# A change to a kernel

A Trainium2 kernel in raw Bass for eight cores. Each change is traced through the code before it is run; then its result is given, and at the end why.

## The inputs

The reference program's inputs, by name, type and shape, before any split over the cores:

~~~text
x: float32 [8, 1024, 128]
adj: int32 [1024, 1024]
L0_gnn_Wq: float32 [128, 128]
L0_gnn_bq: float32 [128]
L0_gnn_Wk: float32 [128, 128]
L0_gnn_bk: float32 [128]
L0_gnn_Wv: float32 [128, 128]
L0_gnn_bv: float32 [128]
L0_gnn_Wo: float32 [128, 128]
L0_gnn_bo: float32 [128]
L0_gnn_gamma: float32 [128]
L0_gnn_beta: float32 [128]
L1_gnn_W: float32 [128, 128]
L1_gnn_a: float32 [256, 1]
L2_gnn_wq: float32 [128, 128]
L2_gnn_bq: float32 [128]
L2_gnn_wk: float32 [128, 128]
L2_gnn_bk: float32 [128]
L2_gnn_wv: float32 [128, 128]
L2_gnn_bv: float32 [128]
L2_gnn_wo: float32 [128, 128]
L2_gnn_bo: float32 [128]
L3_gnn_W: float32 [8, 128, 16]
L3_gnn_a_src: float32 [8, 16]
L3_gnn_a_dst: float32 [8, 16]
L3_gnn_beta_tilde: float32 []
L3_gnn_W_out: float32 [128, 128]
~~~

## The kernel

This version passes the check below. Parts that the changes do not touch are left out, as marked.

~~~python
from contextlib import ExitStack
import numpy as np
import concourse.bass as bass
from concourse import mybir
F32 = mybir.dt.float32
F32R = mybir.dt.float32r
BF16 = mybir.dt.bfloat16
I32 = mybir.dt.int32
ACT = mybir.ActivationFunctionType
ALU = mybir.AluOpType
AX = mybir.AxisListType
P = 128
B, N, D = 8, 1024, 128
T = N // P
HALF = 512
NH = N // HALF
H0, DH0 = 4, 32
H3, DH3 = 8, 16
SLOT3 = 32
SCALE = 1.0 / float(np.sqrt(DH0))
E_HI, E_LO = float(np.exp(10.0)), float(np.exp(-10.0))
BIG = 1e38
FLOOR = -1e30
ALPHA = 0.2
# ... lines 25 to 27 left out
RING = 6
# ... lines 29 to 35 left out
EDGES_EARLY = 5
UNITS2 = T * H0
EARLY_HEADS = 1
WARM = 4
# ... lines 40 to 45 stand in the diff
G0_DONE = 13
FACTORS_SPREAD = (2, 3, 0, 1, 7, 4, 5, 6)
ROW_TILE = 32
FACTORS_KEPT = (3, 7, 2, 6)
# ... lines 50 to 60 left out
WQ, WK, WV, WO = 0, 1, 2, 3
# ... lines 62 to 67 left out
SQUARE = len(MATRICES)
BV0, BO0, GAMMA, BETA, BV2, BO2, A1, _, A3_SRC, A3_DST = range(10)
SIGNALS = (
    "x_in0 x_in1 weights0_in weights_in rows_in x_stored "
    "consts biased "
    "mask0_ready edge_relu amax_t cap_ready mask1_ready "
    "amax_tr amax_row amax_b adjf "
    "beta_e beta_ready wa_ready "
    "g_ready edge_ready maskN_ready v3_zero "
    "dve_link act_link pool_link "
    "k_psum q_psum k0_ready q0_ready k_hi q_hi k_split q_split stack_psum k_stacked q_stacked "
# ... lines 79 to 86 stand in the diff
class Links:
    def __init__(self, eng, sem):
        self.eng, self.sem, self.n = eng, sem, 0
    def __call__(self, ins):
# ... lines 91 to 93 left out
def blocks(ap):
    return ap.rearrange("p (t d) -> p t d", d=P)
def spread(ap, n):
    return ap.unsqueeze(2).broadcast_to((ap.shape[0], ap.shape[1], n))
def repeat(ap, n):
    return ap.unsqueeze(1).broadcast_to((ap.shape[0], n, ap.shape[1]))
def build(nc, a, out):
    with ExitStack() as ctx:
        def sb(name, shape, dt=F32):
            return ctx.enter_context(nc.sbuf_tensor(name, shape, dt))
        def sem(name):
            return ctx.enter_context(nc.semaphore(name))
        edge = sb("edge", [P, T, N])
        mask1 = sb("mask1", [P, T, N], BF16)
        maskB = sb("maskB", [P, T, N], BF16)
        wT = sb("wT", [P, SQUARE, P])
        w1 = sb("w1", [P, P + 1])
        w3 = sb("w3", [P, P + H3])
        w3s = sb("w3s", [P, H3])
        w3w = sb("w3w", [P, 2, P])
# ... lines 114 to 116 left out
        ident = sb("ident", [P, P])
        ones = sb("ones", [P, P])
        beta3 = sb("beta3", [P, 4])
        identB = sb("identB", [P, P], BF16)
        onesB = sb("onesB", [P, 1], BF16)
# ... lines 122 to 126 left out
        xs = sb("xs", [P, N])
        hn = sb("hn", [P, N])
        hT = sb("hT", [P, N])
        vn = sb("vn", [P, N])
        ring = sb("ring", [P, RING, N])
        pair = sb("pair", [P, 2, N])
        tA, tB, tC = (sb(n, [P, N]) for n in ("tA", "tB", "tC"))
        pT = [tA[:], tC[:], xin[:], pair[:, 0, :], pair[:, 1, :], tB[:], hn[:], hT[:]]
        mask_free = maskB[:].rearrange("p t n -> p (t n)").bitcast(F32)
        fac3 = {3: pair[:, 0, :], 7: pair[:, 1, :], 6: xin[:], 2: mask_free[:, 0:N]}
        empty_row = mask_free[0:1, N:2 * N]
        scratch = pair[:, 1, :]
        cn3 = hn[:]
        v3 = sb("v3", [P, T, H3, SLOT3])
# ... lines 141 to 146 stand in the diff
        dm1, c1, d1, rz1 = (small1[:, i, :] for i in range(4))
        v1 = pair[:].rearrange("p a (t c) -> p (a t) c", c=256)
# ... lines 149 to 157 stand in the diff
        dm3, c3, d3, nc3 = (t.rearrange("p (t h) -> p t h", h=H3) for t in (dm3, c3, d3, nc3))
        rz3 = rz3.rearrange("p (g w) -> p g w", g=2)
        with nc.sbuf_tensor("kq0", [P, 2, N], F32) as kq0:
            k0T, q0T = kq0[:, 0, :], kq0[:, 1, :]
        with (nc.sbuf_tensor("parts", [P, 4, N], F32R) as parts,
              nc.sbuf_tensor("stacks", [P, 2 * H0, N], F32R) as stacks):
# ... lines 164 to 169 stand in the diff
        acc = ctx.enter_context(nc.psum_tensor("acc", [P, NH, HALF], F32))
        def slot0(u):
            return (u if u < O0_AT else u + 1) % 3
        slot = [psum[:, i, :] for i in range(3)]
        def cap(u):
            return pair[:, 0, CAPPED.index(u) % 2 * HALF:(CAPPED.index(u) % 2 + 1) * HALF]
        def stack_at(i, h, of_q):
# ... lines 177 to 182 stand in the diff
            if k in by_gpsimd(n):
                return pool_ring3[POOL_ORDER.index((n, k)) % len(pool_ring3)]
            return ring3[VECTOR_ORDER.index((n, k)) % len(ring3)]
        sums3 = acc[:].rearrange("p i c -> p (i c)")
        sums3_nat = [slot[0], slot[1]]
        sums1 = [slot[2].rearrange("p (t c) -> p t c", c=256), acc[:].rearrange("p i (t c) -> p (i t) c", c=256)]
        hx = hn[:]
# ... lines 190 to 192 left out
        S = {name: sem(name) for name in SIGNALS.split()}
# ... lines 194 to 197 left out
        def _(sp):
# ... lines 199 to 201 left out
            sp.dma_start(wT[:, 0:4, :], a["matrices"][:, 0:4, :]).then_inc(S["weights0_in"], 16)
# ... lines 203 to 205 left out
            sp.dma_start(wT[:, 4:SQUARE, :], a["matrices"][:, 4:SQUARE, :]).then_inc(S["weights_in"], 16)
            sp.dma_start(w1[:, 0:P], a["L1_gnn_W"]).then_inc(S["weights_in"], 16)
            sp.dma_start(w3[:, 0:P], a["L3_gnn_W"]).then_inc(S["weights_in"], 16)
            sp.dma_start(beta3[:, 0:1], a["L3_gnn_beta_tilde"].broadcast_to((P, 1))).then_inc(S["weights_in"], 16)
# ... lines 210 to 214 left out
            for i in range(NH):
                cs = slice(i * HALF, (i + 1) * HALF)
                sp.wait_ge(S["x_done"], i + 1)
                sp.dma_start(out[:, cs], xs[:, cs]).then_inc(S["x_stored"], 16)
            sp.wait_ge(S["x_stored"], NH * 16)
        n_weights = 16 * 4
        @block.gpsimd
        def _(pool):
            link = Links(pool, S["pool_link"])
# ... lines 224 to 238 stand in the diff
            link(pool.memset(pick_q[:].bitcast(F32), 0.0))
            pool.tensor_copy(identB[:], ident[:])
            for picked, at in ((pick_k, 1), (pick_k, 3), (pick_q, 2), (pick_q, 3)):
                last = pool.tensor_copy(picked[:, :, at, :], ident[:].rearrange("p (h f) -> p h f", h=H0))
            last.then_inc(S["consts"], 1)
            for i in range(2):
                inverse_deviation(i)
            pool.wait_ge(S["hT_psum"], 2)
# ... lines 247 to 249 left out
            pool.tensor_tensor(blocks(xin[:]), blocks(xin[:]), repeat(rows[:, BETA, :], T),
                               ALU.add).then_inc(S["biased"], 1)
# ... lines 252 to 259 left out
            for m in range(CHUNKS0):
# ... lines 261 to 265 left out
                if m % T and m < CHUNKS0 - 1:
# ... lines 267 to 270 left out
                    pool.tensor_tensor(ctx0[:, half], ctx0[:, half], part0[:, m % 2, :],
                                       ALU.add).then_inc(S["ctx0_added"], 1)
# ... lines 273 to 276 left out
            pool.wait_ge(S["h_ready"], 4)
            for c in range(T):
                if c == 1:
                    for i in range(2):
                        inverse_deviation(i)
                    pool.wait_ge(S["h_ready"], 6)
# ... lines 283 to 297 stand in the diff
                    tile = tile3(n, k)
                    pool.wait_ge(S["t3_ready"], POOL_ORDER.index((n, k)) + 1)
                    pool.tensor_tensor(tile, tile, edge[:, n % T, :], ALU.mult).then_inc(S["p3_pool"], 1)
        @block.tensor
        def _(pe):
            mm = nc.tensor.matmul
            def transpose_blocks(dst, src):
# ... lines 305 to 307 left out
            def transpose_half(dst, src, i):
                for t in range(i * T // 2, (i + 1) * T // 2):
                    last = nc.tensor.transpose(dst[:, t * P:(t + 1) * P], src[:, t * P:(t + 1) * P], ident[:])
                return last
            def keep_clock(dst, products):
                for _ in range(products):
                    mm(dst, ident[:], ident[:], start=True, stop=True)
# ... lines 315 to 320 stand in the diff
                          start=True, stop=True)
            def project_rows(dst, lhs, w, i):
                for t in range(i * T // 2, (i + 1) * T // 2):
                    last = mm(dst[:, t * P:(t + 1) * P], lhs[:, t * P:(t + 1) * P], w, start=True, stop=True)
                return last
# ... lines 326 to 329 left out
            def stack_heads(i, heads=range(H0)):
                cs = slice(i * HALF, (i + 1) * HALF)
                for s in range(2 * heads[0], 2 * heads[-1] + 2):
                    h, of_q = s // 2, s % 2
                    picked, shift = ((pick_k, 1), (pick_q, 2))[of_q]
# ... lines 335 to 340 left out
                    dst = stack_at(i, h, of_q)
                    mm(dst, flat[:, shift * DH0:shift * DH0 + P], parts[:, 0, cs], start=True, stop=False)
                    mm(dst, flat[:, 0:P], parts[:, 1, cs], start=False, stop=True).then_inc(S["stack_psum"], 1)
            def first_projections():
# ... lines 345 to 347 left out
                for i in range(NH):
                    pe.wait_ge(S["hT_ready"], i + 1)
# ... lines 350 to 353 left out
            def queries_keys():
                for i in range(NH):
# ... lines 356 to 358 left out
                    project_T(2, slot[0], wT[:, 4 + WK, :], i).then_inc(S["k_psum"], 1)
# ... lines 360 to 365 left out
            def layer0():
                def scores(n):
# ... lines 368 to 373 left out
                    dst = [slot[slot0(2 * n + h // 2)][:, h % 2 * HALF:(h % 2 + 1) * HALF] for h in range(H0)]
# ... lines 375 to 386 left out
                def values(m):
                    c = m % T
                    pe.wait_ge(S["p0_ready"], 2 * m + 2)
                    if m == 0:
                        pe.wait_ge(S["v_ready"], 1)
                    for k, read, done in ((1, "z0_read", "z0_done"), (0, "ctx0_read", "pv0_done")):
                        if m >= 1:
                            pe.wait_ge(S[read], m)
                        for h in range(H0):
                            lhs = vn[:, c * P + h * DH0:c * P + (h + 1) * DH0] if k == 0 else ones[:, 0:DH0]
                            last = mm(acc[h * DH0:(h + 1) * DH0, k, :], lhs,
                                      ring[:, (2 * m + h // 2) % RING, (h % 2) * HALF:(h % 2 + 1) * HALF],
                                      start=True, stop=True)
                        last.then_inc(S[done], 1)
# ... lines 401 to 414 left out
                late = range(T // 2, T)
# ... lines 416 to 429 left out
            def layer1():
                sums = acc[:].rearrange("p i c -> p (i c)")
                def values(i):
                    for t in range(i * T // 2, (i + 1) * T // 2):
                        last = mm(psum[:, t // 4, t % 4 * 256:t % 4 * 256 + P + 1], hT[:, t * P:(t + 1) * P], w1[:],
                                  start=True, stop=True)
                    return last
                for i in range(2):
                    h_transposed(1, i, sums)
                    if i == 0:
                        pe.wait_ge(S["amax_t"], 1)
                        nc.tensor.transpose(slot[1][0:1, 0:P], amax[:, 0:1], ident[:]).then_inc(S["amax_tr"], 1)
                        pe.wait_ge(S["wa_ready"], 1)
                    project_T(1, sums, wa1[:, 1:2].broadcast_to((P, P)), i).then_inc(S["d1_psum"], 1)
                    project_T(1, slot[2], wa1[:, 0:1].broadcast_to((P, P)), i).then_inc(S["s1_psum"], 1)
                    if i == 0:
                        pe.wait_ge(S["o0_read"], NH)
# ... lines 447 to 467 left out
            def layer2():
                def scores(w):
                    blk, h = w // H0, w % H0
                    if w >= 2:
                        pe.wait_ge(S["nm2_ready"], w - 1)
                    for i in range(NH):
                        cs = slice(i * HALF, (i + 1) * HALF)
                        last = mm(slot[1 - w % 2][:, cs], qs[:, h, blk * P:(blk + 1) * P], ks[:, h, cs],
                                  start=True, stop=True)
                    last.then_inc(S["s2_ready"], 1)
# ... lines 478 to 494 stand in the diff
                    if part == H0 - 1:
                        last.then_inc(S["pv2_done"], 1)
                pe.wait_ge(S["k_stacked"], stacked(1, H0 - 1))
# ... lines 498 to 503 stand in the diff
                    if w >= T_LAG:
# ... lines 505 to 548 stand in the diff
                    return mm(dst[i], ident[rs, at:at + 1].broadcast_to((ROW_TILE, P)), tB[rs, cs],
                              start=True, stop=True)
                def row_factors(heads, dsts):
                    for at, (h, dst) in enumerate(zip(heads, dsts)):
                        for i in range(NH):
                            last = row_factor(h, dst, i, (2 * at + i) % 4)
# ... lines 555 to 557 left out
                pe.wait_ge(S["r3_ready"], NH)
# ... lines 559 to 564 left out
                for n in range(CHUNKS3):
# ... lines 566 to 570 left out
                    if n == G0_DONE:
                        pe.wait_ge(S["o3_ready"], 1)
                        pe.wait_ge(S["p3_ready"], VECTOR_ORDER.index((CHUNKS3 - 1, 0)) + 1)
                        transpose_blocks(sums3_nat[0], tA).then_inc(S["on3_psum"], 1)
# ... lines 575 to 612 left out
        def _(act):
            link = Links(act, S["act_link"])
            go = nc.scalar.activation
# ... lines 616 to 620 left out
            def h_transposed(layer, halves=range(2), at=0):
                for i in halves:
                    act.wait_ge(S["hT_psum"], 2 * layer + i + 1)
                    cs = slice(i * HALF, (i + 1) * HALF)
                    src = acc[:, i, :] if layer == 1 else slot[at][:, cs]
                    go(hT[:, cs], src, ACT.Relu, accum_out=hsum[:, i:i + 1]).then_inc(S["hT_ready"], 1)
# ... lines 627 to 645 left out
            def layer0():
# ... lines 647 to 651 left out
                def inverse_sums(m):
                    act.wait_ge(S["z0_done"], m + 1)
                    if m >= 2:
                        act.wait_ge(S["ctx0_read"], m - 1)
                    go(rzs[:, m % 2, :], acc[:, 1, :], ACT.Ln).then_inc(S["z0_read"], 1)
                    act.wait_ge(S["z0_read"], m + 1)
                    go(rzs[:, m % 2, :], rzs[:, m % 2, :], ACT.Exp, scale=-1.0).then_inc(S["rz0_ready"], 1)
# ... lines 659 to 671 left out
            def edge_powers(chunks):
                for c in chunks:
                    act.wait_ge(S["mask1_ready"], c + 1)
                    link(go(edge[:, c, :], edge[:, c, :], ACT.Ln, scale=amax[:, 3:4], bias=amax[:, 4:5]))
                    go(edge[:, c, :], edge[:, c, :], ACT.Exp, scale=beta3[:, 2:3]).then_inc(S["g_ready"], 1)
            def layer1():
                act.wait_ge(S["s1_shifted"], 1)
                go(tB[:, 0:HALF], tA[:, 0:HALF], ACT.Exp, scale=-(1 - ALPHA)).then_inc(S["r1_ready"], 1)
                act.wait_ge(S["dm1_ready"], 1)
                go(c1, dm1, ACT.Exp, scale=1 - ALPHA)
                go(d1, dm1, ACT.Exp, scale=ALPHA).then_inc(S["c1_ready"], 1)
                act.wait_ge(S["s1_shifted"], 2)
                go(tB[:, HALF:N], tA[:, HALF:N], ACT.Exp, scale=-(1 - ALPHA)).then_inc(S["r1_ready"], 1)
                view = psum[:, 0:2, :].rearrange("p s (k c) -> p (s k) c", c=256)
                act.wait_ge(S["c1_ready"], 1)
                for c in range(T):
                    go(v1[:, c, 0:P], view[:, c, 0:P], ACT.Copy, scale=d1[:, c:c + 1]).then_inc(S["v1_ready"], 1)
# ... lines 689 to 691 left out
                def negative(i):
                    cs = slice(i * HALF, (i + 1) * HALF)
                    act.wait_ge(S["neg1_ready"], i + 1)
                    go(tC[:, cs], tC[:, cs], ACT.Exp).then_inc(S["e1_ready"], 1)
# ... lines 696 to 704 left out
            def layer2():
                def weights(w):
                    act.wait_ge(S["nm2_ready"], w + 1)
                    go(ring[:, w % RING, :], ring[:, w % RING, :], ACT.Exp, scale=-1.0,
                       bias=nm2[:, w:w + 1], accum_out=z2[:, w:w + 1]).then_inc(S["p2_ready"], 1)
                def copy_odd(w):
# ... lines 711 to 741 stand in the diff
                accs = acc[:].rearrange("p i c -> p (i c)")
                act.wait_ge(S["nc3_ready"], 1)
                keep_factors(3, accs)
                for n in range(CHUNKS3):
                    g, c = n // T, n % T
                    for k in by_gpsimd(n):
                        h = 4 * g + k
                        before = POOL_ORDER.index((n, k)) - len(pool_ring3)
                        if before >= 0:
                            act.wait_ge(S["pv3_done"], POOL_ORDER[before][0] + 1)
                        act.wait_ge(S["fac3_ready"], FACTORS_KEPT.index(h) + 1)
                        tile = tile3(n, k)
                        link(go(tile, fac3[h], ACT.Relu, bias=nc3[:, c, h:h + 1]))
                        go(tile, tile, ACT.Identity, bias=c3[:, c, h:h + 1]).then_inc(S["t3_ready"], 1)
                    if n == 1:
                        keep_factors(7, accs)
                        act.wait_ge(S["p3_ready"], VECTOR_ORDER.index((1, 2)) + 1)
                        keep_factors(2, slot[2])
                    if n == T:
                        keep_factors(6, slot[2])
                    if n == T + 1:
                        act.wait_ge(S["pv3_done"], T)
                        go(tA[:], sums3, ACT.Copy).then_inc(S["o3_ready"], 1)
                for i in range(2):
                    act.wait_ge(S["pv3_done"], CHUNKS3 + i)
                    cs = slice(i * HALF, (i + 1) * HALF)
                    go(tC[:, cs], sums3[:, cs], ACT.Copy).then_inc(S["o3_ready"], 1)
                for i in range(2):
                    cs = slice(i * HALF, (i + 1) * HALF)
                    act.wait_ge(S["cT3_psum"], i + 1)
                    go(tA[:, cs], slot[2][:, cs], ACT.Copy).then_inc(S["cT3_ready"], 1)
            act.wait_ge(S["x_in1"], 16)
            act.dma_start(rows[:].rearrange("p r c -> p (r c)"),
                          a["rows"].broadcast_to((P, (A3_DST + 1) * P))).then_inc(S["rows_in"], 16)
# ... lines 776 to 783 left out
            h_transposed(1, [0])
            edge_masks(range(4, T))
            h_transposed(1, [1])
            layer1()
# ... lines 788 to 794 stand in the diff
            link = Links(v, S["dve_link"])
            stats, isds = [0], [0]
            def half_blocks(i):
                return range(T) if i is None else range(i * T // 2, (i + 1) * T // 2)
            def block_stats(i, src):
                for t in half_blocks(i):
                    last = v.bn_stats(bnst[:, t, :], src[:, t * P:(t + 1) * P])
                link(last)
            def norm_stats(i, src):
                block_stats(i, src)
                half_stats(i)
            def half_stats(i):
                for t in half_blocks(i):
                    last = v.bn_aggr(mv[:, t, :], bnst[:, t, :])
                last.then_inc(S["var_ready"], 1)
                stats[0] += 1
            def wait_for_rstd():
                isds[0] += 1
                v.wait_ge(S["isd_ready"], isds[0])
            def norm_apply(i, dst, src):
                wait_for_rstd()
                for t in half_blocks(i):
                    bs = slice(t * P, (t + 1) * P)
                    last = v.tensor_scalar(dst[:, bs], src[:, bs], mv[:, t, 0:1], rstd[:, t:t + 1],
                                           ALU.subtract, ALU.mult)
                return last
            def values(k):
                v.wait_ge(S["v_psum"], k + 1)
                if k == 0:
                    v.wait_ge(S["rows_in"], 16)
                v.tensor_tensor(blocks(vn[:]), blocks(acc[:].rearrange("p i c -> p (i c)")),
                                repeat(rows[:, (BV0, BV2)[k], :], T), ALU.add).then_inc(S["v_ready"], 1)
            def layer0_mask(c):
                v.wait_ge(adjT_in[c], 16)
                v.tensor_scalar(maskB[:, c, :], edge[:, c, :].bitcast(I32), 0.0, -BIG, ALU.is_equal,
                                ALU.mult).then_inc(S["mask0_ready"], 1)
# ... lines 831 to 848 left out
            def edges_as_floats(c):
                v.tensor_scalar(edge[:, c, :], edge[:, c, :].bitcast(I32), 0.0, 0.0, ALU.max, ALU.max,
                                accum_out=largest[:, c:c + 1]).then_inc(S["edge_relu"], 1)
# ... lines 852 to 873 left out
            def layer0():
# ... lines 875 to 884 left out
                def scale(m):
# ... lines 886 to 890 left out
                    dst = part0[:, m % 2, :] if m % T else ctx0[:, half]
# ... lines 892 to 959 left out
            def layer1():
                def shift(i):
                    cs = slice(i * HALF, (i + 1) * HALF)
                    v.wait_ge(S["s1_psum"], i + 1)
                    v.tensor_scalar(tA[:, cs], slot[2][:, cs], dmax1[:, 0:1], -100.0, ALU.add,
                                    ALU.max).then_inc(S["s1_shifted"], 1)
# ... lines 966 to 971 left out
                v.tensor_scalar(dm1, view[:, :, P], dmax1[:, 0:1], None, ALU.subtract).then_inc(S["dm1_ready"], 1)
# ... lines 973 to 976 left out
                for c in range(T):
                    v.wait_ge(S["mask1_ready"], c + 1)
                    v.scalar_tensor_tensor(out=tiles1[c], in0=tB[:], scalar=c1[:, c:c + 1],
                                           in1=mask1[:, c, :], op0=ALU.max, op1=ALU.mult).then_inc(S["p1_ready"], 1)
                for i in range(2):
                    cs, ts = slice(i * HALF, (i + 1) * HALF), slice(i * T // 2, (i + 1) * T // 2)
# ... lines 983 to 985 left out
                    v.tensor_scalar(tC[:, cs], tA[:, cs], 0.0, None, ALU.min).then_inc(S["neg1_ready"], 1)
# ... lines 987 to 994 left out
                    norm_apply(i, hx, xs).then_inc(S["h_ready"], 1)
            def layer2():
                def row_max(w):
                    v.wait_ge(S["s2_ready"], w + 1)
                    v.wait_ge(S["maskN_ready"], w // H0 + 1)
                    if w >= RING:
                        v.wait_ge(S["t2_psum"], 2 * (w - RING + 1))
                    v.tensor_tensor_reduce(out=ring[:, w % RING, :], in0=slot[1 - w % 2], in1=maskB[:, w // H0, :],
                                           scale=-SCALE, scalar=-FLOOR, op0=ALU.add, op1=ALU.min,
                                           accum_out=nm2[:, w:w + 1]).then_inc(S["nm2_ready"], 1)
                def copy_even(w):
# ... lines 1006 to 1057 stand in the diff
                v.tensor_scalar(nc3, c3, -1.0, None, ALU.mult).then_inc(S["nc3_ready"], 1)
                v.wait_ge(S["v3_zero"], 1)
                v.tensor_copy(v3[:, :, :, DH3], d3)
                d3w = spread(d3.rearrange("p t h -> p (t h)"), DH3).rearrange("p (t h) f -> p t h f", h=H3)
                v.tensor_tensor(v3[:, :, :, 0:DH3], view[:, :, 0:P].rearrange("p t (h f) -> p t h f", h=H3), d3w,
                                ALU.mult).then_inc(S["v3_ready"], 1)
                def normalise(g, i):
                    ts = half_blocks(i)
# ... lines 1066 to 1068 left out
                    dst = blocks(cn3)[:, ts[0]:ts[-1] + 1, g * 64:g * 64 + 64]
# ... lines 1070 to 1072 left out
                for at, (n, k) in enumerate(VECTOR_ORDER):
# ... lines 1074 to 1077 left out
                    if at >= len(ring3):
                        v.wait_ge(S["pv3_done"], VECTOR_ORDER[at - len(ring3)][0] + 1)
# ... lines 1080 to 1083 left out
                    v.scalar_tensor_tensor(out=tile3(n, k), in0=slot[k], scalar=c3[:, c, h:h + 1],
                                           in1=edge[:, c, :], op0=ALU.max, op1=ALU.mult).then_inc(S["p3_ready"], 1)
# ... lines 1086 to 1141 left out
~~~

## The check

Each version is built for the chip and then run in the instruction-level simulator with its race detector on. The run must end, and the outputs must be finite and agree with the reference within bounds. A version can fail by a data race, a semaphore race, a deadlock, NaN or inf, wrong values, a read of memory that it has not written, or a refusal by the build. The simulator fills memory that was never written with NaN and refuses most reads of bytes that still belong to an earlier tile.

## Change 1, to the kernel above

~~~diff
--- before.py
+++ after.py
@@ -40,6 +40,9 @@
 WARM1 = 9
 COPY_LAG, T_LAG, VALUES_LAG = 2, 1, 1
 PT_RING = 8
+RZ_AT, MULTIPLY_AT, PROJECT_AT, ADD_AT, STATS_AT = 8, 10, 10, 12, 13
+BLOCKS_IN_LOOP = 6
+PIECES3 = (range(0, 4), range(4, 7), range(7, 8))
 CHUNKS3 = H3 * T // 4
 REFILL = 3
 SHARED = (3, 5, 9, 12)
@@ -79,8 +82,8 @@
     "var_ready isd_ready h_ready hT_psum hT_ready v_psum v_ready "
     "s0_ready e0_done p0_ready z0_done pv0_done z0_read rz0_ready ctx0_read ctx0_added o0_psum o0_read "
     "d1_psum s1_psum v1_psum v1_ready z1_ready s1_shifted dm1_ready r1_ready c1_ready p1_ready n1_psum neg1_ready e1_ready "
-    "s2_ready nm2_ready p2_ready t2_psum t2_even t2_odd pv2_done rz2_ready rzT2_psum rzT2_ready ctx2_ready o2_psum "
-    "degree_psum empty_ready "
+    "s2_ready nm2_ready p2_ready t2_psum t2_even t2_odd pv2_done rz2_ready rzT2_psum rzT2_ready ctx2_ready o2_psum o2_read "
+    "degree_ready degree_psum empty_ready hsum_psum "
     "d3_psum s3_psum v3_psum dmax3_ready s3_shifted r3_ready sums3_read dmaxb3_psum dm3_ready c3_ready nc3_ready "
     "r3_psum fac3_ready v3_ready "
     "p3_ready t3_ready p3_pool pv3_done o3_ready on3_psum on3_read cn3_ready cT3_psum cT3_ready o3_psum x_done")
@@ -141,6 +144,7 @@
         bnst = sb("bnst", [P, T, 6])
         mv = sb("mv", [P, T, 2])
         rstd, minus_half = (sb(n, [P, T]) for n in ("rstd", "minus_half"))
+        minus_one = sb("minus_one", [P, H0])
         dmax1 = sb("dmax1", [P, 2])
         small1 = sb("small1", [P, 4, T])
         small2 = sb("small2", [P, 3, UNITS2])
@@ -149,9 +153,9 @@
         tiles1 = [ring[:, i, :] for i in range(RING)] + [xin[:], vn[:]]
         nm2, z2, rz2 = (small2[:, i, :] for i in range(3))
         adj_stage = v3[:].rearrange("p t h f -> p (t h f)").rearrange("p (s n) -> p s n", s=2)
-        dmax3 = sb("dmax3", [P, 2])
+        dmax3 = sb("dmax3", [P, len(PIECES3) + 1])
         diag3 = sb("diag3", [P, H3])
-        hsum = sb("hsum", [P, NH])
+        hsum = sb("hsum", [P, len(PIECES3)])
         dmaxb3 = sb("dmaxb3", [P, H3])
         sv3 = vn[:, 0:H3 * SLOT3]
         dm3, c3, d3, nc3, rz3 = (vn[:, HALF // 2 + i * T * H3:HALF // 2 + (i + 1) * T * H3] for i in range(5))
@@ -164,6 +168,8 @@
             k_parts, q_parts = parts[:, 0:2, :], parts[:, 2:4, :]
             ks, qs = stacks[:, 0:H0, :], stacks[:, H0:2 * H0, :]
         tiles3 = sb("tiles3", [P, 4 + 2 * H0, N])
+        rzw, ctx2, h3, degrees = (tiles3[:, i, :] for i in range(4))
+        degrees = degrees.bitcast(BF16)[:, 0:N]
         ring3 = [ring[:, i, :] for i in range(RING)] + [hT[:], tC[:]] + [tiles3[:, i, :] for i in range(4)]
         pool_ring3 = [tiles3[:, 4 + i, :] for i in range(2 * H0)]
         psum = ctx.enter_context(nc.psum_tensor("psum", [P, 3, N], F32))
@@ -177,6 +183,25 @@
             return slot[(2 + 2 * h + of_q) % 3][:, i * HALF:(i + 1) * HALF]
         def stacked(i, h):
             return i * H0 + h + 1
+        def block_at(b):
+            return slice(b * P, (b + 1) * P)
+        def pieces3(k):
+            return slice(PIECES3[k][0] * P, (PIECES3[k][-1] + 1) * P)
+        def rz2_of(b):
+            return rzw[:, b % 2 * P:(b % 2 + 1) * P]
+        def rzT2_of(b):
+            return rzw[:, HALF + b % 2 * P:HALF + (b % 2 + 1) * P]
+        def rz_at(b):
+            return acc[:, b % 2, P:2 * P] if b < T - 1 else slot[2][:, HALF:HALF + P]
+        def ctx2_at(b):
+            return acc[:, b % 2, 0:P]
+        def o2_at(b):
+            return acc[:, b % 2, 2 * P:3 * P]
+        def transposed_at(w):
+            return slot[2] if w < UNITS2 - 2 else slot[1 - w % 2]
+        def d3_at(k):
+            at = pieces3(k).stop - pieces3(k).start
+            return (acc[:, 1, 0:at], acc[:, 0, 0:at], slot[1][:, HALF:HALF + at])[k]
         def first_at(i, of_q):
             return slot[1 + i][:, of_q * HALF:(of_q + 1) * HALF]
         def tile3(n, k):
@@ -224,15 +249,27 @@
             isds = [0]
             def inverse_deviation(i):
                 ts = slice(i * T // 2, (i + 1) * T // 2)
+                inverse_deviation_of(ts)
+            def inverse_deviation_of(ts):
                 isds[0] += 1
                 pool.wait_ge(S["var_ready"], isds[0])
                 link(pool.tensor_scalar(rstd[:, ts], mv[:, ts, 1], LN_EPS, None, ALU.add))
                 pool.tensor_tensor(rstd[:, ts], rstd[:, ts], minus_half[:, ts],
                                    ALU.pow).then_inc(S["isd_ready"], 1)
+            def inverse_sums2(b):
+                us = slice(b * H0, (b + 1) * H0)
+                pool.wait_ge(S["p2_ready"], (b + 1) * H0)
+                link(pool.tensor_scalar(rz2[:, us], z2[:, us], 1e-30, None, ALU.max))
+                link(pool.tensor_tensor(rz2[:, us], rz2[:, us], minus_one[:], ALU.pow))
+                if b >= 2:
+                    pool.wait_ge(S["rzT2_psum"], b - 1)
+                pool.tensor_copy(rz2_of(b).rearrange("p (h d) -> p h d", d=DH0),
+                                 spread(rz2[:, us], DH0)).then_inc(S["rz2_ready"], 1)
             link(pool.memset(ident[:], 0.0))
             link(pool.affine_select(out=ident[:], in_=ident[:], compare_op=ALU.not_equal, fill=1.0, base=0,
                                     pattern=[[-1, P]], channel_multiplier=1))
             pool.memset(minus_half[:], -0.5)
+            pool.memset(minus_one[:], -1.0)
             pool.memset(ones[:], 1.0)
             pool.memset(onesB[:], 1.0)
             pool.memset(pick_k[:].bitcast(F32), 0.0)
@@ -283,15 +320,33 @@
                 pool.wait_ge(adj_in[c % 2], 16 * (c // 2 + 1))
                 pool.tensor_scalar(maskB[:, c, :], adj_stage[:, c % 2, :].bitcast(I32), 0.0, -BIG, ALU.is_equal,
                                    ALU.mult).then_inc(S["maskN_ready"], 1)
+                if c == 5:
+                    inverse_sums2(0)
             pool.wait_ge(S["maskN_ready"], T)
             pool.memset(v3[:], 0.0).then_inc(S["v3_zero"], 1)
             pool.tensor_tensor(blocks(xs[:]), blocks(xs[:]), repeat(rows[:, BO2, :], T),
                                ALU.add).then_inc(S["biased"], 1)
+            inverse_sums2(1)
             for c in range(T):
                 pool.wait_ge(S["g_ready"], c + 1)
                 pool.tensor_tensor(edge[:, c, :], edge[:, c, :], mask1[:, c, :], ALU.mult).then_inc(S["edge_ready"], 1)
-            for i in range(2):
-                inverse_deviation(i)
+                if c == 2:
+                    inverse_sums2(2)
+                if c == 5:
+                    inverse_sums2(3)
+            for c in range(1, T):
+                into = degrees if c > 1 else mask1[:, 0, :]
+                last = pool.tensor_tensor(degrees, into, mask1[:, c, :], ALU.add)
+                if c < T - 1:
+                    link(last)
+                if c in (1, 4):
+                    inverse_sums2(4 + c // 4)
+            last.then_inc(S["degree_ready"], 1)
+            inverse_sums2(6)
+            inverse_deviation_of(slice(0, BLOCKS_IN_LOOP))
+            inverse_sums2(7)
+            for b in range(BLOCKS_IN_LOOP, T):
+                inverse_deviation_of(slice(b, b + 1))
             pool.wait_ge(S["edge_ready"], T)
             for n in range(CHUNKS3):
                 for k in by_gpsimd(n):
@@ -315,6 +370,11 @@
             def h_transposed(layer, i, dst):
                 pe.wait_ge(S["h_ready"], 2 * layer + i + 1)
                 transpose_half(dst, hx, i).then_inc(S["hT_psum"], 1)
+            def piece_transposed(k):
+                pe.wait_ge(S["h_ready"], 6 + k + 1)
+                for b in PIECES3[k]:
+                    last = nc.tensor.transpose(slot[2][:, block_at(b)], h3[:, block_at(b)], ident[:])
+                last.then_inc(S["hT_psum"], 1)
             def project_T(layer, dst, w, i):
                 pe.wait_ge(S["hT_ready"], 2 * layer + i + 1)
                 return mm(dst[:, i * HALF:(i + 1) * HALF], w, hT[:, i * HALF:(i + 1) * HALF],
@@ -478,17 +538,19 @@
                 def transposed(w):
                     pe.wait_ge(S["p2_ready"], w + 1)
                     for i, copied in enumerate(("t2_even", "t2_odd")):
-                        if w:
+                        if 0 < w < UNITS2 - 2:
                             pe.wait_ge(S[copied], w)
-                        transpose_half(slot[2], ring[:, w % RING, :], i).then_inc(S["t2_psum"], 1)
+                        transpose_half(transposed_at(w), ring[:, w % RING, :], i).then_inc(S["t2_psum"], 1)
                 def values(blk, part):
                     if part == 0:
+                        if blk >= 2:
+                            pe.wait_ge(S["o2_read"], blk - 1)
                         pe.wait_ge(S["v_ready"], 2)
                         pe.wait_ge(S["t2_even"], H0 * (blk + 1))
                         pe.wait_ge(S["t2_odd"], H0 * (blk + 1))
                     for c in range(part * T // H0, (part + 1) * T // H0):
                         for h in range(H0):
-                            last = mm(acc[h * DH0:(h + 1) * DH0, blk // 4, blk % 4 * P:(blk % 4 + 1) * P],
+                            last = mm(ctx2_at(blk)[h * DH0:(h + 1) * DH0],
                                       vn[:, c * P + h * DH0:c * P + (h + 1) * DH0],
                                       pT[(H0 * blk + h) % PT_RING][:, c * P:(c + 1) * P],
                                       start=(c == 0), stop=(c == T - 1))
@@ -498,6 +560,15 @@
                 pe.wait_ge(S["q_stacked"], stacked(1, H0 - 1))
                 scores(0)
                 scores(1)
+                def inverse_sums(b):
+                    pe.wait_ge(S["rz2_ready"], b + 1)
+                    if b >= 2:
+                        pe.wait_ge(S["rzT2_ready"], b - 1)
+                    nc.tensor.transpose(rz_at(b), rz2_of(b), ident[:]).then_inc(S["rzT2_psum"], 1)
+                def project(b):
+                    pe.wait_ge(S["ctx2_ready"], b + 1)
+                    mm(o2_at(b), ctx2[:, block_at(b)], wT[:, 4 + WO, :],
+                       start=True, stop=True).then_inc(S["o2_psum"], 1)
                 for w in range(UNITS2):
                     if w + 2 < UNITS2:
                         scores(w + 2)
@@ -505,44 +576,62 @@
                         transposed(w - T_LAG)
                     if w >= VALUES_LAG + H0:
                         values((w - VALUES_LAG) // H0 - 1, (w - VALUES_LAG) % H0)
-                for w in range(UNITS2 - T_LAG, UNITS2):
-                    transposed(w)
-                def degrees(i):
-                    for c in range(T):
-                        last = mm(slot[2][0:1, i * HALF:(i + 1) * HALF], onesB[:],
-                                  mask1[:, c, i * HALF:(i + 1) * HALF], start=(c == 0), stop=(c == T - 1))
-                    last.then_inc(S["degree_psum"], 1)
-                for w in range(UNITS2, UNITS2 + VALUES_LAG + H0):
-                    values((w - VALUES_LAG) // H0 - 1, (w - VALUES_LAG) % H0)
-                    if w == UNITS2 + VALUES_LAG + 1:
-                        pe.wait_ge(S["rz2_ready"], 1)
-                        for i in range(2):
-                            transpose_half(slot[0], tA, i).then_inc(S["rzT2_psum"], 1)
-                for i in range(2):
-                    pe.wait_ge(S["ctx2_ready"], i + 1)
-                    project_rows(slot[1], tC, wT[:, 4 + WO, :], i).then_inc(S["o2_psum"], 1)
-                degrees(0)
-                degrees(1)
-                keep_clock(acc[:, 0, 0:P], 10)
+                    for b in range(BLOCKS_IN_LOOP):
+                        if w == H0 * b + RZ_AT:
+                            inverse_sums(b)
+                        if w == H0 * b + PROJECT_AT:
+                            project(b)
+                transposed(UNITS2 - 1)
+                values(T - 2, H0 - 1)
+                inverse_sums(T - 2)
+                values(T - 1, 0)
+                values(T - 1, 1)
+                project(T - 2)
+                values(T - 1, 2)
+                inverse_sums(T - 1)
+                values(T - 1, 3)
             def layer3():
+                def project_piece(dst, w, k):
+                    return mm(dst, w, hT[:, pieces3(k)], start=True, stop=True)
+                def d3(k):
+                    pe.wait_ge(S["hT_ready"], 6 + k + 1)
+                    project_piece(d3_at(k), w3w[:, 0, :], k).then_inc(S["d3_psum"], 1)
+                def s3(k):
+                    project_piece(slot[2][:, pieces3(k)], w3w[:, 1, :], k).then_inc(S["s3_psum"], 1)
+                def v3_rows(blocks):
+                    for b in blocks:
+                        last = mm(psum[:, b // 4, b % 4 * 256:b % 4 * 256 + P + H3], hT[:, block_at(b)], w3[:],
+                                  start=True, stop=True)
+                    return last
+                piece_transposed(0)
+                pe.wait_ge(S["ctx2_ready"], T)
+                mm(o2_at(T - 1), ctx2[:, block_at(T - 1)], wT[:, 4 + WO, :],
+                   start=True, stop=True).then_inc(S["o2_psum"], 1)
+                pe.wait_ge(S["degree_ready"], 1)
                 for i in range(NH):
-                    h_transposed(3, i, slot[0])
-                for i in range(NH):
-                    project_T(3, slot[1], w3w[:, 0, :], i).then_inc(S["d3_psum"], 1)
-                pe.wait_ge(S["empty_ready"], NH)
-                for i in range(NH):
-                    last = project_T(3, slot[2], w3w[:, 1, :], i)
-                last.then_inc(S["s3_psum"], 1)
-                for i in range(NH):
-                    mm(acc[:, 1, 0:P], hsum[:, i:i + 1].broadcast_to((P, P)), w3[:, 0:P],
-                       start=(i == 0), stop=(i == 1))
-                for t in range(T):
-                    if t == T // 2:
-                        pe.wait_ge(S["dmax3_ready"], 1)
-                        mm(acc[:, 0, 0:H3], ones[:], diag3[:], start=True, stop=True).then_inc(S["dmaxb3_psum"], 1)
-                    last = mm(psum[:, t // 4, t % 4 * 256:t % 4 * 256 + P + H3], hT[:, t * P:(t + 1) * P], w3[:],
+                    last = mm(slot[1][0:1, i * HALF:(i + 1) * HALF], onesB[:], degrees[:, i * HALF:(i + 1) * HALF],
                               start=True, stop=True)
-                last.then_inc(S["v3_psum"], 1)
+                last.then_inc(S["degree_psum"], 1)
+                pe.wait_ge(S["o2_read"], T)
+                d3(0)
+                piece_transposed(1)
+                s3(0)
+                v3_rows(range(0, 2))
+                d3(1)
+                piece_transposed(2)
+                v3_rows(range(2, 4))
+                pe.wait_ge(S["empty_ready"], 1)
+                d3(2)
+                s3(1)
+                s3(2)
+                v3_rows(range(4, 6))
+                pe.wait_ge(S["dmax3_ready"], 1)
+                mm(acc[:, 0, 0:H3], ones[:], diag3[:], start=True, stop=True).then_inc(S["dmaxb3_psum"], 1)
+                v3_rows(range(6, 8)).then_inc(S["v3_psum"], 1)
+                for k in range(len(PIECES3)):
+                    last = mm(acc[:, 1, 0:P], hsum[:, k:k + 1].broadcast_to((P, P)), w3[:, 0:P],
+                              start=(k == 0), stop=(k == len(PIECES3) - 1))
+                last.then_inc(S["hsum_psum"], 1)
                 def row_factor(h, dst, i, group):
                     rs, cs = slice(group * ROW_TILE, (group + 1) * ROW_TILE), slice(i * HALF, (i + 1) * HALF)
                     at = group * ROW_TILE + h
@@ -711,31 +800,40 @@
                     act.wait_ge(S["t2_psum"], 2 * w + 2)
                     if w >= PT_RING:
                         act.wait_ge(S["pv2_done"], (w - PT_RING) // H0 + 1)
-                    go(pT[w % PT_RING][:, HALF:N], slot[2][:, HALF:N], ACT.Copy).then_inc(S["t2_odd"], 1)
+                    go(pT[w % PT_RING][:, HALF:N], transposed_at(w)[:, HALF:N], ACT.Copy).then_inc(S["t2_odd"], 1)
+                def keep_inverse(b):
+                    act.wait_ge(S["rzT2_psum"], b + 1)
+                    if b >= 2:
+                        act.wait_ge(S["ctx2_ready"], b - 1)
+                    go(rzT2_of(b), rz_at(b), ACT.Copy).then_inc(S["rzT2_ready"], 1)
                 for w in range(UNITS2):
-                    if w >= COPY_LAG:
+                    for b in range(BLOCKS_IN_LOOP):
+                        if w == H0 * b + MULTIPLY_AT:
+                            keep_inverse(b)
+                    if COPY_LAG <= w < UNITS2 - 1:
                         copy_odd(w - COPY_LAG)
                     weights(w)
-                for w in range(UNITS2 - COPY_LAG, UNITS2):
+                for w in range(UNITS2 - 1 - COPY_LAG, UNITS2):
                     copy_odd(w)
-                for i in range(2):
-                    cs = slice(i * HALF, (i + 1) * HALF)
-                    act.wait_ge(S["rzT2_psum"], i + 1)
-                    go(tC[:, cs], slot[0][:, cs], ACT.Copy).then_inc(S["rzT2_ready"], 1)
-                act.wait_ge(S["nm2_ready"], UNITS2)
-                for i in range(2):
-                    cs = slice(i * HALF, (i + 1) * HALF)
-                    act.wait_ge(S["degree_psum"], i + 1)
-                    go(empty_row[:, cs], slot[2][0:1, cs], ACT.Relu, scale=-1.0,
-                       bias=1.0).then_inc(S["empty_ready"], 1)
+                for b in range(BLOCKS_IN_LOOP, T):
+                    keep_inverse(b)
             def layer3():
+                for k in range(len(PIECES3)):
+                    act.wait_ge(S["hT_psum"], 6 + k + 1)
+                    go(hT[:, pieces3(k)], slot[2][:, pieces3(k)], ACT.Relu,
+                       accum_out=hsum[:, k:k + 1]).then_inc(S["hT_ready"], 1)
+                    if k == 0:
+                        act.wait_ge(S["nm2_ready"], UNITS2)
+                        act.wait_ge(S["degree_psum"], 1)
+                        go(empty_row, slot[1][0:1, :], ACT.Relu, scale=-1.0, bias=1.0).then_inc(S["empty_ready"], 1)
                 for i in range(2):
                     cs = slice(i * HALF, (i + 1) * HALF)
                     act.wait_ge(S["s3_shifted"], i + 1)
                     go(tB[:, cs], tA[:, cs], ACT.Exp, scale=-(1 - ALPHA)).then_inc(S["r3_ready"], 1)
-                act.wait_ge(S["dm3_ready"], 1)
-                go(c3, dm3, ACT.Exp, scale=1 - ALPHA)
-                go(d3, dm3, ACT.Exp, scale=ALPHA).then_inc(S["c3_ready"], 1)
+                    if i == 0:
+                        act.wait_ge(S["dm3_ready"], 1)
+                        go(c3, dm3, ACT.Exp, scale=1 - ALPHA)
+                        go(d3, dm3, ACT.Exp, scale=ALPHA).then_inc(S["c3_ready"], 1)
                 def keep_factors(h, src):
                     act.wait_ge(S["r3_psum"], FACTORS_SPREAD.index(h) + 1)
                     go(fac3[h], src, ACT.Copy).then_inc(S["fac3_ready"], 1)
@@ -788,7 +886,6 @@
             stacked_keys(1)
             edge_powers(range(T - 1, T))
             layer2()
-            h_transposed(3)
             layer3()
         @block.vector
         def _(v):
@@ -1006,52 +1103,87 @@
                     v.wait_ge(S["t2_psum"], 2 * w + 1)
                     if w >= PT_RING:
                         v.wait_ge(S["pv2_done"], (w - PT_RING) // H0 + 1)
-                    v.tensor_copy(pT[w % PT_RING][:, 0:HALF], slot[2][:, 0:HALF]).then_inc(S["t2_even"], 1)
+                    v.tensor_copy(pT[w % PT_RING][:, 0:HALF], transposed_at(w)[:, 0:HALF]).then_inc(S["t2_even"], 1)
+                def multiply(b):
+                    v.wait_ge(S["rzT2_ready"], b + 1)
+                    v.wait_ge(S["pv2_done"], b + 1)
+                    v.tensor_tensor(ctx2[:, block_at(b)], ctx2_at(b), rzT2_of(b),
+                                    ALU.mult).then_inc(S["ctx2_ready"], 1)
+                def add(b):
+                    if b == 0:
+                        v.wait_ge(S["biased"], 2)
+                    v.wait_ge(S["o2_psum"], b + 1)
+                    v.tensor_tensor(xs[:, block_at(b)], xs[:, block_at(b)], o2_at(b),
+                                    ALU.add).then_inc(S["o2_read"], 1)
+                def block_variance(b):
+                    v.wait_ge(S["o2_read"], b + 1)
+                    link(v.bn_stats(bnst[:, b, :], xs[:, block_at(b)]))
+                    return v.bn_aggr(mv[:, b, :], bnst[:, b, :])
+                def variance_done(last):
+                    last.then_inc(S["var_ready"], 1)
+                    stats[0] += 1
+                def normalised(b):
+                    return v.tensor_scalar(h3[:, block_at(b)], xs[:, block_at(b)], mv[:, b, 0:1], rstd[:, b:b + 1],
+                                           ALU.subtract, ALU.mult)
                 for w in range(UNITS2):
                     row_max(w)
                     if w >= COPY_LAG:
                         copy_even(w - COPY_LAG)
-                for w in range(UNITS2 - COPY_LAG, UNITS2):
-                    copy_even(w)
-                v.wait_ge(S["p2_ready"], UNITS2)
-                link(v.tensor_scalar(z2, z2, 1e-30, None, ALU.max))
-                link(v.reciprocal(rz2, z2))
-                v.wait_ge(S["pv2_done"], T - 1)
-                v.tensor_copy(tA[:].rearrange("p (w d) -> p w d", d=DH0), spread(rz2, DH0)).then_inc(S["rz2_ready"], 1)
-                for i in range(2):
+                    for b in range(BLOCKS_IN_LOOP):
+                        if w == H0 * b + MULTIPLY_AT:
+                            multiply(b)
+                        if w == H0 * b + ADD_AT:
+                            add(b)
+                        if w == H0 * b + STATS_AT:
+                            block_variance(b)
+                late = BLOCKS_IN_LOOP - 1
+                add(late)
+                variance_done(block_variance(late))
+                copy_even(UNITS2 - 2)
+                copy_even(UNITS2 - 1)
+                wait_for_rstd()
+                for b in range(3):
+                    normalised(b)
+                multiply(T - 2)
+                normalised(3).then_inc(S["h_ready"], 1)
+                normalised(4)
+                add(T - 2)
+                variance_done(block_variance(T - 2))
+                multiply(T - 1)
+                normalised(5)
+                add(T - 1)
+                variance_done(block_variance(T - 1))
+                wait_for_rstd()
+                normalised(T - 2).then_inc(S["h_ready"], 1)
+            def layer3():
+                def largest3(k):
+                    v.wait_ge(S["d3_psum"], k + 1)
+                    return v.tensor_reduce(dmax3[:, k:k + 1], d3_at(k), AX.X, ALU.max)
+                def shift(i):
                     cs = slice(i * HALF, (i + 1) * HALF)
-                    v.wait_ge(S["rzT2_ready"], i + 1)
-                    v.wait_ge(S["pv2_done"], (i + 1) * T // 2)
-                    v.tensor_tensor(tC[:, cs], acc[:, i, :], tC[:, cs], ALU.mult).then_inc(S["ctx2_ready"], 1)
-                v.wait_ge(S["biased"], 2)
-                for i in range(2):
-                    cs = slice(i * HALF, (i + 1) * HALF)
-                    v.wait_ge(S["o2_psum"], i + 1)
-                    link(v.tensor_tensor(xs[:, cs], xs[:, cs], slot[1][:, cs], ALU.add))
-                    norm_stats(i, xs)
-                for i in range(2):
-                    norm_apply(i, hx, xs).then_inc(S["h_ready"], 1)
-            def layer3():
-                for i in range(2):
-                    v.wait_ge(S["d3_psum"], i + 1)
-                    last = v.tensor_reduce(dmax3[:, i:i + 1], slot[1][:, i * HALF:(i + 1) * HALF], AX.X, ALU.max)
-                link(last)
-                link(v.tensor_tensor(dmax3[:, 0:1], dmax3[:, 0:1], dmax3[:, 1:2], ALU.max))
-                v.tensor_scalar(diag3[:], ident[:, 0:H3], dmax3[:, 0:1], None,
+                    v.wait_ge(S["s3_psum"], 1 if i == 0 else len(PIECES3))
+                    v.tensor_scalar(tA[:, cs], slot[2][:, cs], dmax3[:, 3:4], -100.0, ALU.add,
+                                    ALU.max).then_inc(S["s3_shifted"], 1)
+                largest3(0)
+                wait_for_rstd()
+                v.tensor_scalar(h3[:, block_at(T - 1)], xs[:, block_at(T - 1)], mv[:, T - 1, 0:1], rstd[:, T - 1:T],
+                                ALU.subtract, ALU.mult).then_inc(S["h_ready"], 1)
+                sums = sv3.rearrange("p (h f) -> p h f", h=H3)
+                v.tensor_scalar(sums[:, :, DH3], ones[:, 0:H3], float(N), None, ALU.mult)
+                largest3(1)
+                link(largest3(2))
+                link(v.tensor_reduce(dmax3[:, 3:4], dmax3[:, 0:3], AX.X, ALU.max))
+                v.tensor_scalar(diag3[:], ident[:, 0:H3], dmax3[:, 3:4], None,
                                 ALU.mult).then_inc(S["dmax3_ready"], 1)
-                v.wait_ge(S["s3_psum"], 1)
-                for i in range(2):
-                    cs = slice(i * HALF, (i + 1) * HALF)
-                    v.tensor_scalar(tA[:, cs], slot[2][:, cs], dmax3[:, 0:1], -100.0, ALU.add,
-                                    ALU.max).then_inc(S["s3_shifted"], 1)
+                shift(0)
                 v.wait_ge(S["v3_psum"], 1)
                 view = psum[:, 0:2, :].rearrange("p s (k c) -> p (s k) c", c=256)
                 v.wait_ge(S["dmaxb3_psum"], 1)
                 link(v.tensor_copy(dmaxb3[:], acc[:, 0, 0:H3]))
                 v.tensor_tensor(dm3, view[:, :, P:P + H3], repeat(dmaxb3[:], T),
                                 ALU.subtract).then_inc(S["dm3_ready"], 1)
-                sums = sv3.rearrange("p (h f) -> p h f", h=H3)
-                v.tensor_scalar(sums[:, :, DH3], ones[:, 0:H3], float(N), None, ALU.mult)
+                shift(1)
+                v.wait_ge(S["hsum_psum"], 1)
                 v.tensor_copy(sums[:, :, 0:DH3], acc[:, 1, 0:P].rearrange("p (h f) -> p h f",
                               h=H3)).then_inc(S["sums3_read"], 1)
                 v.wait_ge(S["c3_ready"], 1)
~~~

### Trace

1. Hunks in order.
 - Constants: RZ_AT 8, MULTIPLY_AT and PROJECT_AT 10, ADD_AT 12, STATS_AT 13, six blocks in the loop, PIECES3 of 4, 3 and 1 blocks.
 - Signals: `o2_read`, `degree_ready`, `hsum_psum` added.
 - Buffers: `minus_one`, wider `dmax3` and `hsum`; `rzw`, `ctx2`, `h3`, `degrees` on tiles3[0..3].
 - PSUM helpers: `rz_at`, `ctx2_at`, `o2_at`, `transposed_at`, `d3_at`.
 - GpSimd: `inverse_sums2`, degree sums, three deviation calls.
 - TensorE: `piece_transposed`, per-block layer 2, new layer 3.
 - ScalarE: `keep_inverse`, layer 3 pieces, `empty_row` in one write.
 - VectorE: per-block multiply, add, statistics; new layer 3 head.

2. Do the loop and tail cover every unit? VectorE copies `w - 2` for w=2..31, units 0..29, then 30 and 31. ScalarE copies units 0..28 for w=2..30, then `range(29, 32)`. TensorE transposes 0..30 in the loop, then 31. Values run from (0,0) at w=5 to (6,2) at w=31; the tail has (6,3) and (7,0..3). Block 5 has inverse_sums at 28, multiply and project at 30; add would be at 32, outside, and the tail's `add(late)` has late=5. Complete.

3. Who else owns tiles3[0..3]? `parts` (4N) and `stacks` (8N) leave scope before the 12N `tiles3` is allocated, so the bytes may be shared. The first write is `tensor_copy(rz2_of(0))` after `p2_ready` 4. That follows scores, which TensorE issues after `k_stacked` and `q_stacked` reach 8, when the stacking matmuls have read `parts`. Keys and queries still live in `stacks`. With `parts` first, the four scratch tiles cover `parts` and not `stacks`; that order is the printed one.

4. acc bank b%2 holds ctx2, rz and o2 of block b. Could a `start=True` break an open group? At w=4b+8, `values(b, 3)` precedes `inverse_sums(b)`; at w=4b+10 the open group is block b+1, in the other bank, while `project(b)` writes bank b%2. Block b+2 starts at w=4b+13 after `o2_read` b+1. For block 7, group 7 is open in bank 1 when `inverse_sums(7)` runs, and `rz_at(7)` is slot[2][512:640] instead. The Trainium skill, PSUM page, says a first matmul clears its whole bank's bits in the written quadrants; no open group meets this.

5. Same banks, other engines. ScalarE reads rz_at(b) after `rzT2_psum` b+1; VectorE reads ctx2_at(b) after `rzT2_ready` b+1 and `pv2_done` b+1; TensorE projects after `ctx2_ready` b+1; VectorE adds after `o2_psum` b+1. Each bank has one user at a time. rz_at(7) needs unit 29's odd copy finished: `values(7, 0)` waited `t2_odd` 32.

6. `transposed` drops its wait for w=30 and 31. Unit 30 goes to slot[1], where scores 30 sat; `p2_ready` 31 follows `nm2_ready` 31, so row_max(30) has read it. Unit 31 goes to slot[0] after `p2_ready` 32. No scores follow.

7. rzw reuse, b=2: GpSimd waits `rzT2_psum` 1, so block 0's transpose has read the low part; ScalarE waits `ctx2_ready` 1 before the high part. At b=7 the waits are 6 and 6. The new pow is on [P,4] slices; `minus_one` is set before a linked memset.

8. Can the engines lock? For b=0: VectorE at w=10 needs `rzT2_ready` 1, from ScalarE's start of w=10, from TensorE w=8, from `rz2_ready` 1, from GpSimd after mask 6 and `p2_ready` 4. TensorE at w=10 needs nm2_ready 11 and t2_even 9; row_max(10) and copy_even(8) precede multiply(0). copy_even(8) needs `pv2_done` 1, given at w=8. add(0) at w=12 needs `biased` 2, which GpSimd reaches after its masks and inverse_sums2(0). Middle, b=3: the same offsets, w=20, 22, 24, with `rz2_ready` 4 after edge chunk 5.

9. Tail lock? add(5) needs project(5) at w=30, whose multiply is VectorE w=30. GpSimd does sums 6, waits `var_ready` from block 5, then sums 7. VectorE copies 30 and 31 before waiting for isd, so `values(7, 0)` gets `t2_even` 32. multiply(6) needs inverse_sums(6), which precedes values(7, 0). add(6) needs project(6), after multiply(6). `inverse_sums(7)` needs `rz2_ready` 8, which needs only `var_ready` 7 and p2 32. Ends.

10. Counts. Deviations: three calls on GpSimd, three `variance_done`, three `wait_for_rstd`. Slices 0:6, 6, 7 match the blocks normalised after each wait. `h_ready` reaches 7 at block 3, 8 at block 6, 9 at block 7; `piece_transposed` waits 7, 8, 9.

11. Is `hT` overwritten under unit 31, which pT[7] puts there? ScalarE writes piece 0 after `hT_psum` 7, from transposes issued after `values(7, 3)`; the Trainium skill's TensorE page says matmuls complete in program order. Ordered.

12. Layer 3 banks. Piece 0 is in slot[2]'s first bank, while ScalarE reads rz_at(7) in the second. Pieces 1 and 2 share the second: between them `d3(1)` waits `hT_ready` 8, so piece 1 is read. `s3(0)` follows hT_ready 7; s3(1), s3(2) follow 9. d3(0) enters acc bank 1 after `o2_read` 8; d3(2) enters slot[1]'s upper bank after `empty_ready` 1. v3 rows 6..7 reach that bank after `dmax3_ready`, as do dmaxb3 in acc 0 and hsum in acc 1. shift(0) reads the first bank with s3_psum 1, shift(1) waits 3.

13. Layer 3 waits: VectorE's largest3(0) needs d3(0), which needs only o2_read 8, hT_ready 7 and the degrees. ScalarE takes dm3 between its two Exp halves; VectorE sends shift(0), dm3, shift(1), in that order. No cycle.

14. Degrees: each of seven bf16 adds is linked but the last, which signals; sums are at most 8 if the mask holds 0 or 1, exact in bf16. The matmul is bf16 by bf16 into fp32. `empty_row` overlays maskB, guarded by `nm2_ready` 32.

15. Early `sv3` write into vn: largest3(0) waited `d3_psum` 1, after every values matmul. Later factors in acc depend on a wait in left-out lines; in the old order too r3_ready could precede the sums read. A left-out wait for `empty_ready` 2 cannot be settled here; the printed one went. SBUF growth is about 28 bytes of payload, the total cannot be formed.

16. Forecast: no fault found. The riskiest new access is `inverse_sums(7)` writing slot[2] amid group 7; the separate bank and the `t2_odd` 32 wait close it. The run is expected to pass.

Verdict before the run: it passes the check (chance of passing: 86 in 100).

### Result

The version passed the check. It also gave the right result on a Trainium2 chip.

## Why change 1 passed

A near version failed with a data race:

~~~text
PsumBankConflict: PSUM bank conflict (core 0): DVE READ(acc) and the earlier PE WRITE(acc) both use PSUM bank 6, partitions 0-31, and nothing orders them: the earlier instruction is PE instruction #588 and engine DVE is only synchronized with PE instructions through #579.
Prior Instruction I-1130 :  PE Matmult out=[dt.float32@acc_set+128:[[1024, 32], [1, 128]]] in=[dt.float32@pair_set+1152:[[2048, 128], [1, 128]], dt.float32@vn_set+128:[[1024, 128], [1, 32]]] start_tensor_calc=False stop_tensor_calc=False tile_size=(128, 32) tile_position=(0, 0) 
[cut]
~~~

From that version to this one (the hunks that bear on the fault; 3 others are left out):

~~~diff
--- before.py
+++ after.py
@@ -193,11 +193,14 @@
             return rzw[:, HALF + b % 2 * P:HALF + (b % 2 + 1) * P]
         def rz_at(b):
-            return acc[:, 1 if b < 3 else 0, b % 2 * 2 * P:(b % 2 * 2 + 1) * P]
+            return acc[:, b % 2, P:2 * P] if b < T - 1 else slot[2][:, HALF:HALF + P]
+        def ctx2_at(b):
+            return acc[:, b % 2, 0:P]
         def o2_at(b):
-            return acc[:, 1 if b < 3 else 0, (b % 2 * 2 + 1) * P:(b % 2 * 2 + 2) * P]
+            return acc[:, b % 2, 2 * P:3 * P]
         def transposed_at(w):
             return slot[2] if w < UNITS2 - 2 else slot[1 - w % 2]
         def d3_at(k):
-            return acc[:, 1, :] if k == 0 else acc[:, 0, pieces3(k).start - HALF:pieces3(k).stop - HALF]
+            at = pieces3(k).stop - pieces3(k).start
+            return (acc[:, 1, 0:at], acc[:, 0, 0:at], slot[1][:, HALF:HALF + at])[k]
         def first_at(i, of_q):
             return slot[1 + i][:, of_q * HALF:(of_q + 1) * HALF]
@@ -541,6 +544,6 @@
                 def values(blk, part):
                     if part == 0:
-                        if blk == T // 2:
-                            pe.wait_ge(S["o2_read"], 3)
+                        if blk >= 2:
+                            pe.wait_ge(S["o2_read"], blk - 1)
                         pe.wait_ge(S["v_ready"], 2)
                         pe.wait_ge(S["t2_even"], H0 * (blk + 1))
@@ -548,5 +551,5 @@
                     for c in range(part * T // H0, (part + 1) * T // H0):
                         for h in range(H0):
-                            last = mm(acc[h * DH0:(h + 1) * DH0, blk // 4, blk % 4 * P:(blk % 4 + 1) * P],
+                            last = mm(ctx2_at(blk)[h * DH0:(h + 1) * DH0],
                                       vn[:, c * P + h * DH0:c * P + (h + 1) * DH0],
                                       pT[(H0 * blk + h) % PT_RING][:, c * P:(c + 1) * P],
@@ -1108,5 +1108,5 @@
                     v.wait_ge(S["rzT2_ready"], b + 1)
                     v.wait_ge(S["pv2_done"], b + 1)
-                    v.tensor_tensor(ctx2[:, block_at(b)], acc[:, b // 4, b % 4 * P:(b % 4 + 1) * P], rzT2_of(b),
+                    v.tensor_tensor(ctx2[:, block_at(b)], ctx2_at(b), rzT2_of(b),
                                     ALU.mult).then_inc(S["ctx2_ready"], 1)
                 def add(b):
~~~

It holds because a finished block and the block being accumulated lie in different PSUM banks. `values(1, 0)` is issued at w=9, and `multiply(0)` comes on VectorE at w=10. Its own waits are `rzT2_ready` 1 and `pv2_done` 1. The latest TensorE point that VectorE has waited for is `t2_psum` 17, in `copy_even(8)`, and TensorE gives it before `values(1, 0)`. Nothing orders VectorE's read of block 0 against TensorE's writes in `values(1, 0)`. `ctx2_at` returns `acc[:, b % 2, 0:P]`, so they use separate banks. Block b+2 returns to block b's bank only after `pe.wait_ge(S["o2_read"], blk - 1)`.

The near version used `blk // 4`, placing blocks 0 to 3 in one bank. The PE write in its message is at acc+128 with vn+128 and pair+1152: block 1, head 0, c=1, through `pT[4]`. The printed part of the message names no DVE instruction, but the counts fit `multiply(0)`: if #579 is the transpose that gives `t2_psum` 17, four more transposes and the four c=0 matmuls of block 1 follow, and the next is #588. The columns differ, but the bank does not.

The rule comes from the Trainium skill's PSUM page: two engines must not use one bank and quadrant together, even at different addresses. The message agrees.

The kernel before the change also used `blk // 4`. There the multiply of half i waited for `pv2_done` at `(i + 1) * T // 2`, when no more blocks were due in that bank.

The trace in hindsight. The forecast was right. Step 4 decided it: at w=4b+10 the open group is block b+1 in the other bank, and block b+2 waits for `o2_read` b+1. Step 5 adds the waits within one block.

Step 9 is false where it says `rz2_ready` 8 "needs only `var_ready` 7 and p2 32". `inverse_sums2(7)` also waits for `rzT2_psum` 6, and earlier GpSimd work must finish. TensorE gives count 6 at w=28, so no cycle follows.

The 7 in `var_ready` is a miscount: with the left-out lines it is 9. Step 15 rested on left-out lines for the later factors, a possible wait for `empty_ready` 2 and the space total. The simulator pass settles the points of step 15 for the simulator; the chip run shows a right result.

To carry over. When per-block reads move into a loop that is still accumulating later blocks, compute the PSUM bank of the block read and of the block being written at that same step, and find the wait that guards the bank's reuse.
